# A change to a kernel

A Trainium2 kernel in raw Bass. Each change is traced through the code before it is run; then its result is given, and at the end why.

## The inputs

From the reference program:

~~~python
kernel_name = 'mk_gnn_preln_d4_gnn_r64_a2ced2'
~~~

The reference program's inputs, by name, type and shape:

~~~text
x: float32 [100000, 64]
src: int32 [50000]
dst: int32 [50000]
edge_attr_32: float32 [50000, 32]
edge_type_8: int32 [50000]
edge_weight1: float32 [50000, 1]
L0_gnn_W: float32 [64, 64]
L0_gnn_b: float32 [64]
L1_gnn_weight: float32 [8, 64, 64]
L2_gnn_q1_w: float32 [64, 64]
L2_gnn_q1_b: float32 [64]
L2_gnn_k1_w: float32 [64, 64]
L2_gnn_k1_b: float32 [64]
L2_gnn_v1_w: float32 [64, 64]
L2_gnn_v1_b: float32 [64]
L2_gnn_e1_w: float32 [32, 64]
L2_gnn_s1_w: float32 [64, 64]
L2_gnn_s1_b: float32 [64]
L2_gnn_q2_w: float32 [64, 64]
L2_gnn_q2_b: float32 [64]
L2_gnn_k2_w: float32 [64, 64]
L2_gnn_k2_b: float32 [64]
L2_gnn_v2_w: float32 [64, 64]
L2_gnn_v2_b: float32 [64]
L2_gnn_e2_w: float32 [32, 64]
L2_gnn_s2_w: float32 [64, 64]
L2_gnn_s2_b: float32 [64]
L2_gnn_skip_w: float32 [128, 64]
L2_gnn_skip_b: float32 [64]
L3_gnn_W1: float32 [64, 32]
L3_gnn_b1: float32 [32]
L3_gnn_W2: float32 [32, 64]
L3_gnn_b2: float32 [64]
~~~

## The kernel

This version passes the check below. Parts that the changes do not touch are left out, as marked.

~~~python
import numpy as np
import concourse.bass as bass
from concourse import mybir
from contextlib import ExitStack
fp32 = mybir.dt.float32
i32 = mybir.dt.int32
bf16 = mybir.dt.bfloat16
fp16 = mybir.dt.float16
ALU = mybir.AluOpType
ACT = mybir.ActivationFunctionType
AXX = mybir.AxisListType.X
P = 128
D = 64
DE = 32
MID = 32
# ... lines 16 to 19 left out
J = 16
CHUNK = P * J
STEPS = 49
# ... lines 23 to 25 left out
B = 8
T = STEPS * B
TILES = NP // P
SPARE = 2 * B
PITCH = TILES + SPARE
SLOTS = 4
DEEP = 6
COLS = STEPS * J
HUGE = 3.0e38
S = 16
STAIRS = 74 * S
HALF = S // 2
SLOT = 128
RING = 7 * 512
BLOCKS = STAIRS // S
QUARTERS = 4
WIDE = QUARTERS * P
RUNS = T // QUARTERS
# ... lines 44 to 82 left out
        self.eng, self.sem, self.n = eng, sem, 0
# ... lines 84 to 92 left out
class Room:
# ... lines 94 to 106 left out
    def sb(self, name, shape, dt=fp32):
        return self.stack.enter_context(self.nc.sbuf_tensor(f"{self.name}_{name}", shape, dt))
    def ps(self, name, shape, dt=fp32):
        return self.stack.enter_context(self.nc.psum_tensor(f"{self.name}_{name}", shape, dt))
    def sem(self, name):
        if (self.name, name) in DMA_SIGNALS or name.rstrip("0123456789") in DMA_SIGNALS:
            return self.g.keeper.enter_context(self.nc.semaphore(f"{self.name}_{name}"))
        self.sems.append(self.stack.enter_context(self.nc.semaphore(f"{self.name}_{name}")))
        return self.sems[-1]
def held(eng, sem, value, passed):
    eng.wait_ge(sem, value)
    eng.sem_inc(passed, 1)
# ... lines 119 to 121 left out
def spread(ap, width):
    return ap.unsqueeze(2).to_broadcast([ap.shape[0], ap.shape[1], width])
def each_group(row, groups):
    return row.unsqueeze(1).to_broadcast([row.shape[0], groups, row.shape[1]])
def grouped(ap, width):
    return ap.rearrange("p (g f) -> p g f", f=width)
# ... lines 128 to 130 left out
def build(nc, a, out):
    with ExitStack() as ctx:
        def keep(name, shape, dt=fp32):
            return ctx.enter_context(nc.sbuf_tensor(name, shape, dt))
        def table(name, rows, width):
            return nc.dram_tensor(name, (rows, width), fp32, kind="Internal").ap()
# ... lines 137 to 140 left out
        g.passed = ctx.enter_context(nc.semaphore("passed"))
# ... lines 142 to 155 left out
        g.same = nc.dram_tensor("same", (P, (T + S) * P), bf16, kind="Internal").ap()
        g.ident = keep("ident", [P, P])
        g.ones = keep("ones", [P, P])
        g.eps = keep("eps", [P, 1])
        g.dinv = keep("dinv", [P, PITCH])
        g.across = keep("across", [P, P])
        g.steep = keep("steep", [P, STAIRS])
# ... lines 163 to 168 left out
        with ExitStack() as early:
            def brief(name, shape, dt=fp32):
                return early.enter_context(nc.sbuf_tensor(name, shape, dt))
# ... lines 172 to 217 left out
class Graph:
    def __init__(self):
        self.w = {}
        self.edge = {}
def setw(g, name, ap):
    g.w[name] = ap
def setedge(g, name, ap):
    g.edge[name] = ap
def wide_load(eng, tile, flat, sem, shift=0):
# ... lines 227 to 230 left out
def setup(nc, g, a):
    w = g.w
    PARTS = ((0, 512), (512, 1024), (1024, STAIRS))
    with Room(nc, g, "setup") as r:
        src_i, dst_i, next_i, later_i, some_i = (r.sb(n, [P, WIDE], i32) for n in ("src_i", "dst_i", "next_i", "later_i", "some_i"))
        src, norm, jump, src_row, dst_row, high, follow = (r.sb(n, [P, WIDE]) for n in (
            "src", "norm", "jump", "src_row", "dst_row", "high", "follow"))
        diag = r.sb("diag", [P, 2, P])
        tile_no, last = r.sb("tile_no", [P, QUARTERS]), r.sb("last", [P, QUARTERS])
        last_i = r.sb("last_i", [P, QUARTERS], i32)
        step_no = r.sb("step_no", [P, STAIRS])
        past = [r.sb(f"past{q}", [P, STAIRS]) for q in range(QUARTERS)]
        ones_row, path = r.sb("ones_row", [1, STAIRS]), r.sb("path", [1, STAIRS])
# ... lines 244 to 250 stand in the diff
        path_hbm = nc.dram_tensor("path_hbm", (BLOCKS, S), fp32, kind="Internal").ap()
        ps_steep, ps_path = r.ps("ps_steep", [P, 3 * 512]), r.ps("ps_path", [P, 3 * 512])
        ps_row = [r.ps(f"ps_row{k}", [P, WIDE]) for k in range(2)]
        cleared, loaded, weights, attrs, numbered, link_s, row_made, passed, turned, taken, stepped, path_made, path_put, path_in, ends_made, ends_turned, line_put = (
            r.sem(n) for n in ("cleared", "loaded", "weights", "attrs", "numbered", "link", "row_made", "passed", "turned", "taken", "stepped",
                               "path_made", "path_put", "path_in", "ends_made", "ends_turned", "line_put"))
        turns = ((src_row, g.edge["src_row"]), (dst_row, None), (src, g.edge["src"]), (g.dst_wide, g.edge["dst"]),
                 (norm, g.edge["norm"]))
        with nc.Block() as block:
            @block.gpsimd
            def _(pool):
                nc.gpsimd.iota(step_no[:, :], pattern=[[1, STAIRS]], base=0, channel_multiplier=0,
# ... lines 263 to 265 left out
                nc.gpsimd.iota(at[:, :], pattern=[[1, S]], base=0, channel_multiplier=S,
                               allow_small_or_imprecise_dtypes=True).then_inc(numbered, 1)
                nc.gpsimd.iota(g.across[:, :], pattern=[[1, P]], base=0, channel_multiplier=0,
# ... lines 269 to 272 left out
                pool.wait_ge(cleared, 1)
                nc.gpsimd.affine_select(out=g.ident[:, :], in_=g.zeros[:, 0:P], compare_op=ALU.not_equal, fill=1.0,
                                        base=0, pattern=[[-1, P]], channel_multiplier=1).then_inc(numbered, 1)
            @block.sync
            def _(sp):
                sp.wait_ge(cleared, 1)
# ... lines 279 to 281 left out
                wide_load(sp, src_i, a["src"], loaded)
# ... lines 283 to 285 left out
                sp.dma_start(g.attr[E:P * T, :].rearrange("(p k) d -> p (k d)", p=16),
                             g.zeros[0:16, 0:(P * T - E) * DE // 16]).then_inc(attrs, 16)
                for tab in (*g.acc0, g.t0, g.x1, g.x2, g.g1, g.h1, g.g2, g.h2, g.t3, g.t4):
                    width = tab.shape[1]
                    sp.dma_start(tab.rearrange("(p t) d -> p (t d)", t=PITCH)[:, TILES * width:PITCH * width],
                                 g.zeros[:, 0:SPARE * width]).then_inc(attrs, 16)
                sp.wait_ge(row_made, 1)
                sp.dma_start(g.src_line, src[0:RUNS, :]).then_inc(line_put, 16)
# ... lines 294 to 296 left out
                sp.dma_start(edge[0:BLOCKS, :], path_hbm).then_inc(path_in, 16)
                sp.dma_start(before[1:BLOCKS, :], path_hbm[0:BLOCKS - 1, :]).then_inc(path_in, 16)
# ... lines 299 to 303 left out
            def _(dve):
# ... lines 305 to 316 left out
                v.memset(before[:, :], 0.0).then_inc(cleared, 1)
# ... lines 318 to 328 left out
                for q in range(QUARTERS):
                    v.tensor_scalar(past[q][:, :], step_no[:, :], last[:, q:q + 1], None, ALU.is_gt).then_inc(passed, 1)
# ... lines 331 to 340 left out
                link(v.tensor_copy(src[:, :], src_i[:, :]))
# ... lines 342 to 348 left out
                v.scalar_tensor_tensor(g.steep[:, :], step_no[:, :], -float(P), ps_steep[:, 0:STAIRS], ALU.mult, ALU.add)
# ... lines 350 to 361 left out
                firsts, lasts = ps_row[0][:, 0:P], ps_row[0][:, P:2 * P]
                first, final = g.dst_wide[:, 0:1], g.dst_wide[:, WIDE - 1:WIDE]
                v.tensor_scalar(g.first_first[:, :], firsts, first, None, ALU.is_equal)
                v.tensor_scalar(g.first_last[:, :], lasts, first, None, ALU.is_equal)
                v.tensor_scalar(g.last_first[:, :], firsts, final, None, ALU.is_equal)
                v.tensor_scalar(g.last_last[:, :], lasts, final, None, ALU.is_equal)
                dve.wait_ge(path_in, 32)
                link(v.tensor_tensor(node[:, :], at[:, :], edge[:, :], ALU.subtract))
                link(v.tensor_tensor(moved[:, :], edge[:, 0:1], before[:, 0:1], ALU.subtract))
                link(v.tensor_scalar(moved[:, :], moved[:, :], -float(D), float(S * D), ALU.mult, ALU.add))
                link(v.tensor_scalar(at[:, :], node[:, :], node[:, 0:1], None, ALU.subtract))
                v.tensor_scalar(g.steps[:, 0:S], edge[:, :], float(MID), None, ALU.mult)
# ... lines 374 to 379 stand in the diff
                v.tensor_scalar(g.steps[:, 2 * S:3 * S], ahead[:, :], float(SLOT), None, ALU.mult)
                link(v.tensor_scalar(edge_bank[:, :], ahead[:, :], float(HALF - 1), None, ALU.is_equal))
# ... lines 382 to 389 stand in the diff
                v.tensor_scalar(g.places[:, 0:1], edge[:, 0:1], float(D), None, ALU.mult)
                v.tensor_copy(g.places[:, 2:3], node[:, 0:1])
                v.tensor_scalar(g.places[:, 3:4], edge[:, 0:1], float(P), None, ALU.mult)
                v.tensor_scalar(g.blocks[:, 0:1], node[:, 0:1], float(MID), None, ALU.mult)
                link(v.tensor_scalar(ended[:, :], node[:, 0:1], float(S), 0.0, ALU.subtract, ALU.max))
                v.tensor_copy(g.blocks[:, 2:3], ended[:, :])
                v.tensor_scalar(g.blocks[:, 3:4], ended[:, :], float(MID), None, ALU.mult)
                v.tensor_scalar(g.blocks[:, 4:5], node[:, 0:1], float(D), None, ALU.mult)
                v.tensor_scalar(g.blocks[:, 5:6], moved[:, :], 0.0, None, ALU.max)
                link(v.tensor_copy(one_i[:, :], edge[:, S - 1:S]))
                link(v.tensor_scalar(one_i[:, :], one_i[:, :], 3, None, ALU.logical_shift_right))
                link(v.tensor_copy(need[:, :], one_i[:, :]))
                link(v.tensor_scalar(g.blocks[:, 1:2], need[:, :], 1.0, None, ALU.add))
            @block.tensor
            def _(pe):
                pe.wait_ge(passed, QUARTERS)
# ... lines 406 to 410 left out
                for lo, hi in PARTS:
                    for q in range(QUARTERS):
                        done = nc.tensor.matmul(ps_path[:, lo:hi], g.ones[0:RUNS, :], past[q][0:RUNS, lo:hi],
                                                start=(q == 0), stop=(q == QUARTERS - 1))
                done.then_inc(stepped, 1)
                pe.wait_ge(row_made, 1)
                for n, (of, _) in enumerate(turns):
                    if n >= 2:
                        pe.wait_ge(taken, n - 1)
                    for q in range(QUARTERS):
                        done = nc.tensor.transpose(ps_row[n % 2][:, q * P:q * P + RUNS], of[0:RUNS, q * P:(q + 1) * P], g.ident[0:RUNS, 0:RUNS])
                    done.then_inc(turned, 1)
# ... lines 423 to 425 left out
                nc.tensor.matmul(ps_row[0][:, P:2 * P], g.ones[:, :], diag[:, 1, :], start=True, stop=True).then_inc(ends_turned, 1)
            @block.scalar
            def _(act):
                act.wait_ge(cleared, 1)
                count = 0
                def load(dst, src):
                    act.dma_start(dst, src).then_inc(weights, 16)
# ... lines 433 to 452 left out
class Counter:
    HALVES = ((0, 512), (512, COLS))
    def __init__(self, nc, r):
# ... lines 456 to 461 left out
        self.blank = r.sb("blank", [P, 512], bf16)
        self.counts = r.ps("counts", [P, 1024])
        self.columns, self.blanked, self.hot, self.used, self.counted, self.root, self.rooted = (r.sem(n) for n in (
# ... lines 465 to 468 left out
    def split(self, dve, link, index):
        nc = self.nc
        nc.vector.memset(self.blank[:, :], 0.0).then_inc(self.blanked, 1)
# ... lines 472 to 478 left out
    def one_hot(self, dve, b):
        dve.wait_ge(self.used, b.number + 1)
        for t in range(B):
            at = bass.ds(b.number * B + t, 1)
            self.nc.vector.tensor_scalar(self.hot_part[:, b.slot, t, :], self.iota[:, 0:P], self.part_f[:, at], None, ALU.is_equal)
            last = self.nc.vector.tensor_scalar(self.hot_col[:, b.slot, t, :], self.iota[:, :], self.col_f[:, at], None, ALU.is_equal)
        last.then_inc(self.hot, 1)
    def begin(self, pe):
        pe.wait_ge(self.blanked, 1)
        for lo, hi in self.HALVES:
            self.nc.tensor.matmul(self.counts[:, lo:hi], self.blank[:, 0:P], self.blank[:, 0:hi - lo], start=True, stop=False,
                                  skip_group_check=True)
    def count(self, pe, b):
        pe.wait_ge(self.hot, b.number + 1)
# ... lines 493 to 497 left out
    def end(self, pe):
        for lo, hi in self.HALVES:
            last = self.nc.tensor.matmul(self.counts[:, lo:hi], self.blank[:, 0:P], self.blank[:, 0:hi - lo], start=False, stop=True,
                                         skip_group_check=True)
# ... lines 502 to 511 left out
def out_degrees(nc, g):
    with Room(nc, g, "deg") as r:
        counter = Counter(nc, r)
        link_s = r.sem("link")
# ... lines 516 to 537 left out
def times(nc, to, left, weight, n, start=True, stop=True):
# ... lines 539 to 547 left out
def diffusion_dense(nc, g, a):
    W = J * D
    with Room(nc, g, "dd") as r:
        x, cen, lo, hi = ([r.sb(f"{n}{k}", [P, W]) for k in range(DEEP)] for n in ("x", "cen", "t0", "base"))
        sq, hT, h0, rl = ([r.sb(f"{n}{k}", [P, W]) for k in range(2)] for n in ("sq", "hT", "h0", "rl"))
        sums, sd = r.sb("sums", [P, DEEP, J]), r.sb("sd", [P, DEEP, J])
# ... lines 554 to 559 left out
        x_free, o_free, link_s, squared, centred, summed, rooted, normed, turned, evac, product, h_made, mixed, relued, scaled, ready, cleared, lo_made, blended = (r.sem(n) for n in (
            "x_free", "o_free", "link", "squared", "centred", "summed", "rooted", "normed", "turned", "evac", "product", "h_made", "mixed", "relued", "scaled", "ready", "cleared", "lo_made", "blended"))
        with nc.Block() as block:
            @block.sync
            def _(sp):
                sp.sem_inc(x_free, DEEP)
                view = a["x"]
                def load(b):
                    sp.wait_ge(x_free, b.number + 1)
                    if isinstance(b.number, int) and b.number == STEPS - 1:
                        sp.dma_start(x[b.slot][:, LAST_FULL * D:W], g.zeros[:, LAST_FULL * D:W]).then_inc(cleared, 16)
                        sp.wait_ge(cleared, 16)
# ... lines 572 to 580 left out
            def _(dve):
                link = Link(dve, link_s)
                def centre(b):
# ... lines 584 to 586 left out
                    mean_off(nc, link, x[s][:, :], cen[s][:, :], sums[:, s, :], J).then_inc(centred, 1)
                def variance(b):
                    s = b.slot
                    dve.wait_ge(squared, b.number + 1)
                    nc.vector.tensor_reduce(sd[:, s, :], grouped(sq[s % 2][:, :], D), AXX, ALU.add).then_inc(summed, 1)
                def scale(b):
# ... lines 593 to 595 left out
                    nc.vector.tensor_tensor(grouped(cen[s][:, :], D), grouped(cen[s][:, :], D), spread(sd[:, s, :], D), ALU.mult).then_inc(normed, 1)
                def close(b):
# ... lines 598 to 601 left out
                    nc.vector.tensor_tensor(grouped(h0[s % 2][:, :], D), grouped(psH[s % 2][:, :], D), each_group(g.w["b0"][:, :], J), ALU.add).then_inc(h_made, 1)
# ... lines 603 to 608 left out
            def _(act):
                def norm(b):
                    s = b.slot
                    act.wait_ge(centred, b.number + 1)
                    if not (isinstance(b.number, int) and b.number < 2):
                        act.wait_ge(summed, b.number - 1)
                    nc.scalar.activation(sq[s % 2][:, :], cen[s][:, :], ACT.Square).then_inc(squared, 1)
                def root(b):
                    s = b.slot
                    act.wait_ge(summed, b.number + 1)
                    nc.scalar.activation(sd[:, s, :], sd[:, s, :], ACT.Sqrt, bias=g.eps[:, :], scale=1.0 / D).then_inc(rooted, 1)
                def turn(b):
# ... lines 621 to 639 left out
            def _(pe):
                def turn(b):
# ... lines 642 to 647 left out
                pipeline(pe, order=[(0, turn), (2, nothing)], slots=DEEP)
            @block.gpsimd
            def _(pool):
                pool.sem_inc(scaled, 2)
                def mix(b):
                    s = b.slot
                    at = bass.ds(b.number * J, J)
                    held(pool, h_made, b.number + 1, g.passed)
                    nc.gpsimd.tensor_tensor(grouped(lo[s][:, :], D), grouped(h0[s % 2][:, :], D), spread(g.dis[:, at], D), ALU.mult).then_inc(lo_made, 1)
                    held(pool, blended, b.number + 1, g.passed)
                    pool.sem_inc(x_free, 1)
                    held(pool, relued, b.number + 1, g.passed)
                    held(pool, lo_made, b.number + 1, g.passed)
                    pool.sem_inc(scaled, 1)
                    nc.gpsimd.tensor_tensor(hi[s][:, :], hi[s][:, :], rl[s % 2][:, :], ALU.add).then_inc(mixed, 1)
                    held(pool, mixed, b.number + 1, g.passed)
                    nc.gpsimd.tensor_tensor(grouped(hi[s][:, :], D), grouped(hi[s][:, :], D), spread(grow[:, at], D), ALU.mult).then_inc(ready, 1)
                pipeline(pool, mix, slots=DEEP)
def gather(nc, buf, table, rows, sem, groups=B):
    width = table.shape[1]
    for t in range(groups):
        nc.gpsimd.indirect_dma_start(buf[:, t * width:(t + 1) * width], None, table,
                                     bass.IndirectOffsetOnAxis(ap=rows[:, t:t + 1], axis=0)).then_inc(sem, 16)
def diffusion_edges(nc, g):
    C = B * P
    with Room(nc, g, "de") as r:
        sums = r.sb("sums", [P, (T + S) * D])
# ... lines 675 to 704 stand in the diff
                    held(pool, copied, need, g.passed)
                    held(pool, joined, need, g.passed)
                    for t in range(B):
                        j = b * B + t
                        if j >= 2:
                            held(pool, added[j % 2], 16 * (j // 2), g.passed)
                        nc.gpsimd.indirect_dma_start(g.acc0[j % 2], bass.IndirectOffsetOnAxis(ap=put[:, j:j + 1], axis=0),
                                                     sums[:, j * D:(j + 1) * D], None, compute_op=ALU.add).then_inc(added[j % 2], 16)
                for k in range(2):
                    pool.wait_ge(added[k], 16 * (T // 2))
            @block.sync
            def _(sp):
                of = g.t0.rearrange("(p t) d -> p (t d)", t=PITCH)
                line = g.src_line.rearrange("r w -> (r w)")
                def load_line(b):
                    sp.dma_start(src_rows[b % 2][:, :, :].rearrange("p b q -> p (b q)"),
                                 line[b * C:(b + 1) * C].unsqueeze(0).to_broadcast([P, C])).then_inc(src_in[b % 2], 16)
# ... lines 722 to 767 stand in the diff
                        dve.wait_ge(kept, b // 2)
                    v.tensor_tensor(same[s][:, :, :], src_rows[s][:, :, :], spread(src, P), ALU.is_equal).then_inc(same_made, 1)
                    dve.wait_ge(same_made, b + 1)
                    link(v.tensor_tensor(above[:, :, :], same[s][:, :, :], each_group(later[:, :], B), ALU.mult))
                    link(v.tensor_reduce(dup[:, :], above[:, :, :], AXX, ALU.max))
# ... lines 773 to 799 stand in the diff
                def registers(m, h, lo, tops):
                    n = HALF * len(tops)
                    regs = [nc.tensor.alloc_register(f"de_step{m}_{h}_{lo}_{k}") for k in range(n)]
                    nc.tensor.load(regs, g.opens[m:m + 1, h, lo:lo + n])
                    return [pe.snap(x, donate=True, min_val=0, max_val=tops[k // HALF]) for k, x in enumerate(regs)]
                def select(u):
                    m, h = u // 2, u % 2
# ... lines 807 to 833 stand in the diff
                for u in range(1, 2 * BLOCKS):
                    select(u)
                    expand(u - 1)
                expand(2 * BLOCKS - 1)
            @block.scalar
            def _(act):
                def turn(u):
                    act.wait_ge(picked, u + 1)
                    if u >= 2:
                        act.wait_ge(summed, u - 1)
                    nc.scalar.activation(pick[u % 2][:, :, :].rearrange("p n q -> p (n q)"), ps_pick[u % 2][:, :], ACT.Copy).then_inc(pick_copied, 1)
                def keep(n):
# ... lines 846 to 856 stand in the diff
                        keep(u // 2 - 1)
                keep(BLOCKS - 1)
def diffusion_close(nc, g):
    W = J * D
    with Room(nc, g, "dc") as r:
        base, acc = ([r.sb(f"{n}{k}", [P, W]) for k in range(SLOTS)] for n in ("base", "acc"))
        tiny = r.sb("tiny", [P, COLS])
        x_in, stored = ([r.sem(f"{n}{k}") for k in range(SLOTS)] for n in ("x_in", "stored"))
        free, link_s, ready = (r.sem(n) for n in ("free", "link", "ready"))
        with nc.Block() as block:
            @block.sync
            def _(sp):
# ... lines 869 to 875 left out
            def _(dve):
                link = Link(dve, link_s)
                link(nc.vector.tensor_scalar(tiny[:, :], g.dis[:, :], 0.05, None, ALU.mult))
                def close(b):
# ... lines 880 to 883 left out
                    nc.vector.tensor_tensor(grouped(base[s][:, :], D), grouped(base[s][:, :], D), spread(tiny[:, bass.ds(b.number * J, J)], D), ALU.mult).then_inc(ready, 1)
# ... lines 885 to 895 left out
def merge_rows(nc, g, name, msgs, base, to, alpha=None, counts=None):
    W = B * D
    with Room(nc, g, name) as r:
        hot = [r.sb(f"hot{k}", [P, S, P]) for k in range(2)]
        blank = r.sb("blank", [P, SLOT])
        local = [r.sb(f"local{k}", [P, S * SLOT]) for k in range(2)]
        win = [r.sb(f"win{k}", [P, (S + 1) * D]) for k in range(3)]
        ps = [r.ps(f"ps{k}", [P, S * SLOT]) for k in range(2)]
        base_in = [r.sem(f"base_in{k}") for k in range(3)]
        stored = r.sem("stored")
        blanked, zeroed, scaled, copied, hot_made, summed, opened, added, counted, counted_all = (r.sem(n) for n in (
            "blanked", "zeroed", "scaled", "copied", "hot_made", "summed", "opened", "added", "counted", "counted_all"))
        def ready_by(m):
            return min(STEPS, 2 * m + 2)
        with nc.Block() as block:
            @block.sync
            def _(sp):
                of = base.rearrange("(p t) d -> p (t d)", t=PITCH)
                out = to.rearrange("(p t) d -> p (t d)", t=PITCH)
                def at(m, kind):
# ... lines 916 to 918 left out
                def store(m):
# ... lines 920 to 923 left out
                    sp.dma_start(out[:, bass.ds(first, S * D)], win[m % 3][:, 0:S * D]).then_inc(stored, 16)
                for m in range(BLOCKS):
# ... lines 926 to 931 left out
                    sp.dma_start(win[m % 3][:, :], of[:, bass.ds(first, (S + 1) * D)]).then_inc(base_in[m % 3], 16)
                store(BLOCKS - 2)
                store(BLOCKS - 1)
                sp.wait_ge(stored, 16 * BLOCKS)
            @block.scalar
            def _(act):
                def copy(m):
# ... lines 939 to 941 left out
                    if alpha is not None and (m == 0 or ready_by(m) > ready_by(m - 1)):
                        act.wait_ge(scaled, ready_by(m))
                    if m >= 2:
                        act.wait_ge(summed, m - 1)
                    nc.scalar.activation(grouped(local[m % 2][:, :], SLOT)[:, :, 0:D], grouped(msgs[:, bass.ds(first, S * D)], D), ACT.Copy).then_inc(copied, 1)
                def clear(m):
# ... lines 948 to 950 left out
                    nc.scalar.activation(grouped(ps[m % 2][:, :], SLOT)[:, :, 0:width], each_group(blank[:, 0:width], S), ACT.Copy).then_inc(zeroed, 1)
                act.wait_ge(blanked, 1)
# ... lines 953 to 959 left out
            def _(pe):
                for m in range(BLOCKS):
# ... lines 962 to 964 left out
                    at = [pe.snap(x, donate=True, min_val=0, max_val=n * SLOT) for n, x in enumerate(regs)]
# ... lines 966 to 968 left out
                    for n in range(S):
                        done = nc.tensor.matmul(ps[k][:, (S - 1 - n) * SLOT:S * SLOT][:, bass.ds(at[n], SLOT)], hot[k][:, n, :], local[k][:, bass.ds(at[n], SLOT)],
# ... lines 971 to 973 left out
            def _(dve):
# ... lines 975 to 986 left out
                for m in range(BLOCKS + 1):
# ... lines 988 to 993 left out
                    if m >= 1:
                        n = m - 1
                        here = win[n % 3]
                        dve.wait_ge(base_in[n % 3], 16 * (n // 3 + 1))
                        if n >= 1:
                            reg = nc.vector.alloc_register(f"{name}_moved{n}")
                            nc.vector.load(reg, g.blocks[n:n + 1, 5:6])
                            at = dve.snap(reg, donate=True, min_val=0, max_val=S * D)
# ... lines 1002 to 1025 left out
def relation_messages(nc, g, a, msgs):
    W = B * D
    C = B * P
    with Room(nc, g, "re") as r:
# ... lines 1030 to 1034 left out
        sums, sd = r.sb("sums", [P, B]), [r.sb(f"sd{k}", [P, B]) for k in range(4)]
# ... lines 1036 to 1040 left out
        free, link_s, numbered, centred, squared, summed, rooted, turned, evac, typed, product, made = (r.sem(n) for n in (
            "free", "link", "numbered", "centred", "squared", "summed", "rooted", "turned", "evac", "typed", "product", "made"))
        tail = E - (STEPS - 1) * C
        with nc.Block() as block:
# ... lines 1045 to 1064 left out
            def _(dve):
# ... lines 1066 to 1081 left out
                def mask(b):
# ... lines 1083 to 1090 left out
                def close(b):
                    s = b.slot
                    at = slice(b.number * B, (b.number + 1) * B)
# ... lines 1094 to 1103 left out
            def _(act):
# ... lines 1105 to 1109 left out
                def turn(b):
# ... lines 1111 to 1130 left out
            def _(pe):
                def turn(b):
# ... lines 1133 to 1161 left out
def attention_scores(nc, g, name, nodes, normalise, weights, biases, dense, scores, values):
# ... lines 1163 to 1168 left out
    with Room(nc, g, name + "s") as r:
# ... lines 1170 to 1175 left out
        if normalise:
            sq = [r.sb(f"sq{k}", [P, C]) for k in range(2)]
            sums, sd = r.sb("sums", [P, 2, J]), [r.sb(f"sd{k}", [P, 2, J]) for k in range(2)]
# ... lines 1179 to 1184 left out
        with nc.Block() as block:
# ... lines 1186 to 1214 left out
            def _(pe):
                def turn(b):
# ... lines 1217 to 1229 left out
                def project(b):
# ... lines 1231 to 1234 left out
                    for to, w in ((psK, wk), (psV, wv)):
                        for h in range(2):
                            nc.tensor.matmul(to[:, h * 256:(h + 1) * 256], eaT[s % 2][:, h * P:(h + 1) * P], we[:, :], start=True, stop=False,
                                             skip_group_check=True)
                            for k in range(2):
                                j = 2 * h + k
                                last = nc.tensor.matmul(to[:, j * P:(j + 1) * P], hsT[s % 2][:, j * P:(j + 1) * P], w[:, :], start=False, stop=(k == 1),
                                                        skip_group_check=True)
# ... lines 1243 to 1259 left out
            def _(act):
# ... lines 1261 to 1268 left out
                def turn(b):
# ... lines 1270 to 1329 left out
def segment_softmax(nc, g, name, by_tile):
    with Room(nc, g, name + "m") as r:
# ... lines 1332 to 1336 left out
        both = r.sb("both", [P, 2])
        tail = r.sb("tail", [P, 1])
        two = r.sb("two", [P, 1])
        ps = r.ps("ps", [P, 2 * P])
# ... lines 1341 to 1344 left out
        link_s, spread_s, rows_s, shifted, exped = (r.sem(n) for n in ("link", "diag", "rows", "shifted", "exped"))
# ... lines 1346 to 1413 left out
def skip_dense(nc, g):
    W = J * D
    with Room(nc, g, "sk") as r:
# ... lines 1417 to 1419 left out
        sums, sd = r.sb("sums", [P, DEEP, J]), r.sb("sd", [P, DEEP, J])
# ... lines 1421 to 1522 left out
def gcn_edges(nc, g, name, nodes, acc, middle):
    W = B * MID
    LAST_BANK = 3 * 512 // SLOT
    with Room(nc, g, name) as r:
        msgs = r.sb("msgs", [P, T * MID])
        hot = [r.sb(f"hot{k}", [P, S, P]) for k in range(2)]
        blank = r.sb("blank", [P, 512], bf16)
        ring, fixed = r.ps("ring", [P, RING]), r.ps("fixed", [P, 512])
        got = [r.sem(f"got{k}") for k in range(4)]
        acc_in = r.sem("acc_in")
        arrived, blanked, hot_made, summed, added, link_s, done_made = (r.sem(n) for n in (
            "arrived", "blanked", "hot_made", "summed", "added", "link", "done_made"))
        done = [r.sb(f"done{k}", [P, S * MID]) for k in range(3)]
# ... lines 1536 to 1538 left out
        with nc.Block() as block:
# ... lines 1540 to 1553 left out
            if middle is not None:
                @block.scalar
                def _(act):
                    to = middle.rearrange("(p t) d -> p (t d)", t=PITCH)
                    for m in range(1, BLOCKS + 1):
                        if m < BLOCKS:
                            at = nc.scalar.alloc_register(f"{name}_out{m}")
# ... lines 1561 to 1570 left out
            def _(pe):
                pe.wait_ge(blanked, 1)
                for m in range(BLOCKS):
# ... lines 1574 to 1576 left out
                    of = [pe.snap(x, donate=True, min_val=0, max_val=(T - 1) * MID) for x in regs[0:S]]
# ... lines 1578 to 1585 left out
                    for n in range(S):
# ... lines 1587 to 1591 left out
                        done = nc.tensor.matmul(ring[:, bass.ds(to[n], SLOT)], hot[k][:, n, :],
# ... lines 1593 to 1724 left out
~~~

## The check

Each version is built for the chip and then run in the instruction-level simulator with its race detector on. The run must end, and the outputs must be finite and agree with the reference within bounds. A version can fail by a data race, a semaphore race, a deadlock, NaN or inf, wrong values, a read of memory that it has not written, or a refusal by the build. The simulator fills memory that was never written with NaN and refuses most reads of bytes that still belong to an earlier tile.

## Change 1, to the kernel above

~~~diff
--- before.py
+++ after.py
@@ -244,7 +244,7 @@
         at, edge, before = (r.sb(n, [P, S]) for n in ("at", "edge", "before"))
         node = r.sb("node", [P, S])
         one_i, odd_i = (r.sb(n, [P, 1], i32) for n in ("one_i", "odd_i"))
-        odd, turn = r.sb("odd", [P, 1]), r.sb("turn", [P, 1])
+        odd, turn, over, lift = r.sb("odd", [P, 1]), r.sb("turn", [P, 1]), r.sb("over", [P, 1]), r.sb("lift", [P, S])
         ends_i = r.sb("ends_i", [P, 1], i32)
         ahead, edge_bank, other_bank = (r.sb(n, [P, S]) for n in ("ahead", "edge_bank", "other_bank"))
         need, ended, moved = (r.sb(n, [P, 1]) for n in ("need", "ended", "moved"))
@@ -374,6 +374,7 @@
                 link(v.tensor_scalar(odd_i[:, :], odd_i[:, :], 1, None, ALU.bitwise_and))
                 link(v.tensor_copy(odd[:, :], odd_i[:, :]))
                 link(v.tensor_scalar(turn[:, :], odd[:, :], -2.0 * SLOT, float(SLOT), ALU.mult, ALU.add))
+                link(v.tensor_scalar(over[:, :], odd[:, :], 1024.0, None, ALU.mult))
                 link(v.tensor_scalar(odd[:, :], odd[:, :], float(RING - SLOT), None, ALU.mult))
                 v.tensor_scalar(g.steps[:, S:2 * S], at[:, :], turn[:, :], odd[:, :], ALU.mult, ALU.add)
                 link(v.tensor_scalar(ahead[:, :], edge[:, :], edge[:, 0:1], None, ALU.subtract))
@@ -382,8 +383,9 @@
                 link(v.tensor_scalar(other_bank[:, :], ahead[:, :], float(S - 1), None, ALU.is_equal))
                 link(v.tensor_tensor(edge_bank[:, :], edge_bank[:, :], other_bank[:, :], ALU.add))
                 v.tensor_scalar(g.opens[:, :, 0:HALF], grouped(ahead[:, :], HALF), float(P), None, ALU.mult)
+                link(v.tensor_scalar(lift[:, :], ahead[:, :], float(HALF), over[:, :], ALU.is_lt, ALU.mult))
                 link(v.tensor_tensor(ahead[:, :], ahead[:, :], edge_bank[:, :], ALU.subtract))
-                v.tensor_scalar(g.opens[:, :, HALF:2 * HALF], grouped(ahead[:, :], HALF), float(D), None, ALU.mult)
+                v.scalar_tensor_tensor(g.opens[:, :, HALF:2 * HALF], grouped(ahead[:, :], HALF), float(D), grouped(lift[:, :], HALF), ALU.mult, ALU.add)
                 link(v.tensor_scalar(edge_bank[:, :], edge_bank[:, :], -float(D), float(D), ALU.mult, ALU.add))
                 link(v.scalar_tensor_tensor(edge_bank[:, :], at[:, :], float(2 * D), edge_bank[:, :], ALU.mult, ALU.add))
                 v.tensor_copy(g.opens[:, :, 2 * HALF:3 * HALF], grouped(edge_bank[:, :], HALF))
@@ -675,30 +677,34 @@
         put = r.sb("put", [P, T], i32)
         src_rows = [r.sb(f"src_rows{k}", [P, B, P]) for k in range(2)]
         same = [r.sb(f"same{k}", [P, B, P], bf16) for k in range(2)]
-        later_f, later, above = r.sb("later_f", [P, P]), r.sb("later", [P, P], bf16), r.sb("above", [P, B, P], bf16)
+        later, above = r.sb("later", [P, P], bf16), r.sb("above", [P, B, P], bf16)
         dup, toward = r.sb("dup", [P, B]), r.sb("toward", [P, B])
-        blank = r.sb("blank", [P, 512], bf16)
+        blank = r.sb("blank", [P, P], bf16)
         hot = [r.sb(f"hot{k}", [P, S, P], bf16) for k in range(2)]
-        near = [r.sb(f"near{k}", [P, S * P], bf16) for k in range(2)]
+        near = [r.sb(f"near{k}", [P, S * P], bf16) for k in range(3)]
         win = [r.sb(f"win{k}", [P, (2 * S + 1) * D]) for k in range(2)]
         pick = [r.sb(f"pick{k}", [P, HALF, P]) for k in range(2)]
         ps_pick = [r.ps(f"ps_pick{k}", [P, HALF * P]) for k in range(2)]
-        ps = [r.ps(f"ps{k}", [P, S * D]) for k in range(2)]
-        src_in, same_in, win_in = ([r.sem(f"{n}{k}") for k in range(2)] for n in ("src_in", "same_in", "win_in"))
+        fixed = r.ps("fixed", [P, 512])
+        ring = r.ps("ring", [P, 3 * 512])
+        low = (ring[:, 0:512], ring[:, 1024:1536])
+        high = ring[:, 512:1024]
+        KEPT = (512 - P) // B * B
+        src_in, win_in = ([r.sem(f"{n}{k}") for k in range(2)] for n in ("src_in", "win_in"))
+        same_in = [r.sem(f"same_in{k}") for k in range(3)]
         added = [r.sem(f"added{k}") for k in range(2)]
         same_put = r.sem("same_put")
         link_s, mask, blanked, cleared, same_made, put_made, hot_made, picked, pick_copied, summed, copied, joined, kept = (r.sem(n) for n in (
             "link", "mask", "blanked", "cleared", "same_made", "put_made", "hot_made", "picked", "pick_copied", "summed", "copied", "joined", "kept"))
-        EARLY = 3 * S * D
         def ready_by(m):
             return min(STEPS, 2 * m + 2)
         with nc.Block() as block:
             @block.gpsimd
             def _(pool):
-                nc.gpsimd.affine_select(out=later_f[:, :], in_=g.ones[:, :], compare_op=ALU.is_gt, fill=0.0,
+                nc.gpsimd.affine_select(out=above[:, 0, :], in_=g.ones[:, :], compare_op=ALU.is_gt, fill=0.0,
                                         base=0, pattern=[[1, P]], channel_multiplier=-1).then_inc(mask, 1)
-                nc.gpsimd.memset(sums[:, EARLY:], 0.0).then_inc(cleared, 1)
-                held(pool, cleared, 2, g.passed)
+                nc.gpsimd.memset(win[0][:, :], 0.0)
+                nc.gpsimd.memset(win[1][:, :], 0.0).then_inc(blanked, 1)
                 for b in range(STEPS):
                     held(pool, put_made, b + 1, g.passed)
                     need = pool.value_load(g.places[2 * b + 1:2 * b + 2, 1:2], min_val=1, max_val=BLOCKS)
@@ -722,46 +728,48 @@
                 load_line(0)
                 load_line(1)
                 sp.wait_ge(blanked, 1)
-                for k in range(S * P // 512):
-                    sp.dma_start(g.same[:, T * P + k * 512:T * P + (k + 1) * 512], blank[:, :]).then_inc(same_put, 16)
-                pads = S * P // 512
-                made = 0
-                for m in range(BLOCKS):
-                    for b in range(made, ready_by(m)):
+                sp.dma_start(g.same[:, T * P:(T + S) * P].rearrange("p (s q) -> p s q", q=P), each_group(blank[:, :], S)).then_inc(same_put, 16)
+                pads = 1
+                def keep(m):
+                    for b in range(ready_by(m - 1) if m else 0, ready_by(m)):
                         sp.wait_ge(same_made, b + 1)
                         sp.dma_start(g.same[:, b * C:(b + 1) * C], same[b % 2][:, :, :].rearrange("p b q -> p (b q)")).then_inc(same_put, 16)
                         if b + 2 < STEPS:
                             load_line(b + 2)
-                    made = ready_by(m)
-                    sp.wait_ge(same_put, 16 * (pads + made))
+                    sp.wait_ge(same_put, 16 * (pads + ready_by(m)))
                     sp.sem_inc(kept, 1)
+                keep(0)
+                for m in range(BLOCKS):
                     regs = [nc.sync.alloc_register(f"de_at{m}_{k}") for k in range(2)]
                     nc.sync.load(regs[0], g.places[m:m + 1, 3:4])
                     nc.sync.load(regs[1], g.blocks[m:m + 1, 4:5])
                     at = sp.snap(regs[0], donate=True, min_val=0, max_val=(T - 1) * P)
                     tile = sp.snap(regs[1], donate=True, min_val=0, max_val=(TILES - 1) * D)
+                    if m >= 3:
+                        sp.wait_ge(picked, 2 * (m - 2))
+                    sp.dma_start(near[m % 3][:, :], g.same[:, bass.ds(at, S * P)]).then_inc(same_in[m % 3], 16)
+                    if m + 1 < BLOCKS and ready_by(m + 1) > ready_by(m):
+                        keep(m + 1)
                     if m >= 2:
                         sp.wait_ge(summed, 2 * (m - 1))
                     else:
                         sp.wait_ge(blanked, 2)
                     sp.dma_start(grouped(win[m % 2][:, D:], 2 * D)[:, :, 0:D],
                                  of[:, bass.ds(tile, S * D)].rearrange("p (t d) -> p t d", d=D)).then_inc(win_in[m % 2], 16)
-                    if m >= 2:
-                        sp.wait_ge(picked, 2 * (m - 1))
-                    sp.dma_start(near[m % 2][:, :], g.same[:, bass.ds(at, S * P)]).then_inc(same_in[m % 2], 16)
             @block.vector
             def _(dve):
                 link = Link(dve, link_s)
                 v = nc.vector
                 v.memset(blank[:, :], 0.0).then_inc(blanked, 1)
-                v.memset(win[0][:, :], 0.0)
-                v.memset(win[1][:, :], 0.0).then_inc(blanked, 1)
-                v.memset(sums[:, 0:EARLY], 0.0).then_inc(cleared, 1)
+                v.tensor_copy(fixed[:, 0:P], g.across[:, :])
+                v.tensor_copy(fixed[:, P:P + KEPT], g.edge["src"][:, 0:KEPT])
+                v.memset(sums[:, 0:D], 0.0).then_inc(cleared, 1)
+                dve.wait_ge(cleared, 1)
                 dve.wait_ge(mask, 1)
-                link(v.tensor_copy(later[:, :], later_f[:, :]))
+                link(v.tensor_copy(later[:, :], above[:, 0, :]))
                 def compare(b):
                     s = b % 2
-                    src = g.edge["src"][:, b * B:(b + 1) * B]
+                    src = fixed[:, P + b * B:P + (b + 1) * B] if (b + 1) * B <= KEPT else g.edge["src"][:, b * B:(b + 1) * B]
                     row = g.edge["src_row"][:, b * B:(b + 1) * B]
                     dve.wait_ge(src_in[s], 16 * (b // 2 + 1))
                     if b >= 2:
@@ -773,27 +781,26 @@
                     link(v.tensor_scalar(toward[:, :], row, -1.0, g.dummy_row[:, :], ALU.mult, ALU.add))
                     link(v.tensor_tensor(toward[:, :], toward[:, :], dup[:, :], ALU.mult))
                     v.tensor_tensor(put[:, b * B:(b + 1) * B], toward[:, :], row, ALU.add).then_inc(put_made, 1)
-                made = 0
+                for b in range(ready_by(0)):
+                    compare(b)
                 for m in range(BLOCKS + 1):
                     if m < BLOCKS:
-                        for b in range(made, ready_by(m)):
-                            compare(b)
-                        made = ready_by(m)
                         if m >= 2:
                             dve.wait_ge(picked, 2 * (m - 1))
-                        v.tensor_tensor(hot[m % 2][:, :, :], each_group(g.across[:, :], S), spread(g.steep[:, m * S:(m + 1) * S], P),
+                        v.tensor_tensor(hot[m % 2][:, :, :], each_group(fixed[:, 0:P], S), spread(g.steep[:, m * S:(m + 1) * S], P),
                                         ALU.is_equal).then_inc(hot_made, 1)
                     if m >= 1:
                         n = m - 1
                         reg = nc.vector.alloc_register(f"de_first{n}")
                         nc.vector.load(reg, g.places[n:n + 1, 0:1])
                         here = sums[:, bass.ds(dve.snap(reg, donate=True, min_val=0, max_val=(T - 1) * D), D)]
-                        dve.wait_ge(cleared, 1 if n < 2 else 2)
                         if n >= 1:
                             dve.wait_ge(copied, n)
                             dve.wait_ge(joined, n)
                         dve.wait_ge(summed, 2 * n + 2)
-                        v.tensor_tensor(here, here, ps[n % 2][:, 0:D], ALU.add).then_inc(joined, 1)
+                        v.tensor_tensor(here, here, low[n % 2][:, 0:D], ALU.add).then_inc(joined, 1)
+                    for b in range(ready_by(m), ready_by(m + 1)):
+                        compare(b)
             @block.tensor
             def _(pe):
                 pe.wait_ge(blanked, 1)
@@ -807,27 +814,30 @@
                     of = registers(m, h, 0, [(S - 1) * P])
                     if h == 0:
                         pe.wait_ge(hot_made, m + 1)
-                        pe.wait_ge(same_in[m % 2], 16 * (m // 2 + 1))
+                        pe.wait_ge(same_in[m % 3], 16 * (m // 3 + 1))
                     if u >= 2:
                         pe.wait_ge(pick_copied, u - 1)
                     for n in range(HALF):
-                        done = nc.tensor.matmul(ps_pick[u % 2][:, n * P:(n + 1) * P], hot[m % 2][:, h * HALF + n, :], near[m % 2][:, bass.ds(of[n], P)],
+                        done = nc.tensor.matmul(ps_pick[u % 2][:, n * P:(n + 1) * P], hot[m % 2][:, h * HALF + n, :], near[m % 3][:, bass.ds(of[n], P)],
                                                 start=True, stop=True)
                     done.then_inc(picked, 1)
                 def expand(u):
                     m, h = u // 2, u % 2
-                    both = registers(m, h, HALF, [(S - 2) * D, (2 * S - 1) * D])
+                    both = registers(m, h, HALF, [3 * 512 - 2 * D, (2 * S - 1) * D])
                     k = m % 2
                     if h == 0:
                         if m >= 2:
                             pe.wait_ge(copied, m - 1)
                             pe.wait_ge(joined, m - 1)
-                        for z in range(S * D // 512):
-                            nc.tensor.matmul(ps[k][:, z * 512:(z + 1) * 512], blank[:, 0:P], blank[:, :], start=True, stop=False, skip_group_check=True)
+                        nc.tensor.matmul(low[k], blank[:, :], each_group(blank[:, :], 4), start=True, stop=False, skip_group_check=True)
                         pe.wait_ge(win_in[k], 16 * (m // 2 + 1))
+                    else:
+                        if m >= 1:
+                            pe.wait_ge(copied, m)
+                        nc.tensor.matmul(high, blank[:, :], each_group(blank[:, :], 4), start=True, stop=False, skip_group_check=True)
                     pe.wait_ge(pick_copied, u + 1)
                     for n in range(HALF):
-                        done = nc.tensor.matmul(ps[k][:, bass.ds(both[n], 2 * D)], pick[u % 2][:, n, :], win[k][:, bass.ds(both[HALF + n], 2 * D)],
+                        done = nc.tensor.matmul(ring[:, bass.ds(both[n], 2 * D)], pick[u % 2][:, n, :], win[k][:, bass.ds(both[HALF + n], 2 * D)],
                                                 start=False, stop=(n == HALF - 1), skip_group_check=True)
                     done.then_inc(summed, 1)
                 select(0)
@@ -846,11 +856,11 @@
                     reg = nc.scalar.alloc_register(f"de_rest{n}")
                     nc.scalar.load(reg, g.places[n:n + 1, 0:1])
                     at = act.snap(reg, donate=True, min_val=0, max_val=(T - 1) * D)
-                    act.wait_ge(cleared, 1 if n < 2 else 2)
                     act.wait_ge(summed, 2 * n + 2)
-                    nc.scalar.activation(sums[:, bass.ds(at + HALF * D, HALF * D)], ps[n % 2][:, HALF * D:S * D], ACT.Copy)
+                    nc.scalar.activation(sums[:, bass.ds(at + S * D, D)], g.zeros[:, 0:D], ACT.Copy)
+                    nc.scalar.activation(sums[:, bass.ds(at + HALF * D, HALF * D)], high, ACT.Copy)
                     act.wait_ge(joined, n + 1)
-                    nc.scalar.activation(sums[:, bass.ds(at + D, (HALF - 1) * D)], ps[n % 2][:, D:HALF * D], ACT.Copy).then_inc(copied, 1)
+                    nc.scalar.activation(sums[:, bass.ds(at + D, (HALF - 1) * D)], low[n % 2][:, D:HALF * D], ACT.Copy).then_inc(copied, 1)
                 for u in range(2 * BLOCKS):
                     turn(u)
                     if u >= 2 and u % 2 == 0:
~~~

### Trace

1. Hunks in order.
   - Setup allocates `over` and `lift`. It computes `over = odd*1024` and `lift = (ahead < 8)*over`, and adds `lift` into the middle third of `g.opens`.
   - Edge buffers: `later_f` goes, `blank` shrinks to [128,128], and `near` has three slots. PSUM `ps` becomes `fixed` (1 bank) and `ring` (3 banks: `low[0]`, `high`, `low[1]`).
   - Pool: the mask goes into `above[:, 0, :]`. The `win` memsets come here with `then_inc(blanked, 1)`. The large `sums` memset and the `cleared` wait go.
   - Sync: one pad DMA, a `keep` function, and `near` loaded before `win`.
   - Vector: copies into `fixed`, `sums[:, 0:D]` cleared, and compares moved behind the join.
   - Tensor: `near[m % 3]`, separate openings of `low` and `high`, and targets in `ring`.
   - Scalar: zeroes one further tile and copies from `high` and `low`.

2. Setup arithmetic. Does `over` read `odd` before it is rewritten? `link(v.tensor_scalar(over...` stands before the rewrite, on the same engine. `lift` reads `ahead` before `ahead - edge_bank`. For an odd block, ahead 0 gives 1024, and ahead 7 gives 6*64+1024 = 1408, so the 128 columns end at 1536. Ahead 8 gives 512, and ahead 15 gives 14*64 = 896, ending at 1024. For an even block, ahead 7 gives 384, ending at 512. No write crosses a bank, and the largest value equals the new bound `3 * 512 - 2 * D` = 1408. How `odd` starts is left out, but it drives the block-parity `turn`, so it reads as the block's parity.

3. PSUM space: `ps_pick` takes 4 banks, `fixed` 1 and `ring` 3, which is 8 of 8. SBUF gains 4096 bytes for `near` and loses 512 + 768, so growth is small. The total cannot be formed from the printed lines.

4. `fixed` operands. KEPT = 384//8*8 = 384. Compare b=47 reads columns 128+376 to 512, and b=48 goes to `g.edge["src"]`. Each Vector instruction has one PSUM input only (`fixed`), the other being `src_rows` or `g.steep` in SBUF. That respects the PSUM page of the Trainium skill, where a second PSUM tensor input is read as zeros. The writes are fp32. The copies precede the memset that increments `cleared`, and `dve.wait_ge(cleared, 1)` closes the same-engine read. No other engine touches that bank.

5. Mask: Pool writes `above[:, 0, :]` and increments `mask`. Vector waits on it, copies into `later` under `link`, and only then lets compare overwrite `above`. That is ordered.

6. The semaphore `blanked`. Before, both increments came from Vector: `blank` first, then `win[1]`, so value 1 meant `blank` was cleared. Now Vector has `v.memset(blank[:, :], 0.0).then_inc(blanked, 1)` and Pool has `nc.gpsimd.memset(win[1][:, :], 0.0).then_inc(blanked, 1)`. Is one ordered behind the other? Pool's stream is `affine_select`, memset, memset, with no wait in the printed lines. Vector's memset of `blank` stands first among the printed lines of its block and waits on nothing from Pool. They are independent.

7. Waiters on `blanked`. Sync issues `load_line(0)`, `load_line(1)`, then `sp.wait_ge(blanked, 1)`, then a DMA whose source is `blank`. Value 1 can come from Pool alone, with Vector's memset not done, and then the pad DMA reads an unwritten `blank`. Nothing earlier on Sync depends on Vector. `pe.wait_ge(blanked, 1)` has the same fault, although `blank` is first used by PE in `expand(0)`, after `hot_made`, which follows Vector's memset. The wait for 2 before the first `win` loads needs both increments and is sound.

8. Might such a mixed count be tolerable, since the old `cleared` also had two engines? There Scalar's `wait_ge(cleared, 1)` came after `turn` had waited on `picked`. That came from PE after `hot_made`, hence after Vector's increment, so the threshold was already met on every schedule. Sync has no such chain here. Timing favours Vector, because 128 bf16 columns are far shorter than Pool's select and two 2112-column memsets. Time is not an order, though, and the overview page says engines synchronise only through semaphores.

9. `sums` coverage. Vector clears tile 0. Block n writes tiles at+8 to at+15, at+1 to at+7, and zero at at+16; its first tile was filled by the previous block, which starts at most 16 tiles earlier. The last zero ends at (391+17)*64 = (T+S)*D, in bounds. The join waits on `copied` n.

10. Banks of `ring`. `edge` advances by 0 or 1 per step, as `node = at - edge` on a path suggests. So tiles n<8 have ahead ≤ 7 and the first half touches only `low[k]`. The second half opens `high` after `copied >= m`, when Scalar has read it for block m-1. `low[k]` is reopened after `copied` and `joined` reach m-1. Vector reads `low` while Scalar reads `high`, and Scalar reads `low` after `joined`. No two engines share a bank.

11. Opening matmul: the output is [128,512] and the moving operand is [128,4,128] with a zero step. The counts agree at 512. Whether the builder demands equal ranks is not shown, and the Trainium skill does not say.

12. Progress.
    - `near[m]` is issued before `keep(m+1)`. `keep(m+1)` needs compares that follow join m-1, which needs `expand(2m-1)`, which follows `select(2m)`, which needs `near[m]`: already issued.
    - `kept` reaches 25 at m=24, and compare 48 needs 24.
    - Slot reuse: `near` at m=3 waits `picked` 2, that is, block 0.
    - `expand(2m+1)` waits `copied` m, from `keep(m-1)` behind Scalar's `turn(2m)`; together these need `picked` 2m+1, from `select(2m)` earlier on PE, `summed` 2m and `joined` m. No cycle appears.

13. DRAM: block m's window ends by tile 16m+15, and `keep(m+1)` writes from tile 16m+16, so they are disjoint. The pad and the first two batches are all counted at 16*(1+2).

14. Weighing: the only fault found is the threshold 1 on `blanked`, which two unordered increments can meet. It appears at the start of `diffusion_edges` on every schedule as a missing order. The pad DMA's read of `blank` is then also unordered with its memset, so a report as a data race is the neighbouring possibility. The forecast is a semaphore race.

Verdict before the run: it fails with a semaphore race (chance of passing: 13 in 100).

### Result

The version failed with a semaphore race.

~~~text
SemaphoreRace: PE (I-6969) waits for semaphore $170 de_blanked >= 1, which can be met by DVE (I-5513) (incremented it to 1) and also by Pool (I-1879) (incremented it to 2): on hardware the wait may pass after either.
~~~

## Trying a fix

Steps 6 and 7 found this fault. `$170 de_blanked >= 1` is PE's wait; DVE I-5513 is the `blank` memset and raises it to 1, Pool I-1879 is the `win[1]` memset and raises it to 2. A repair must give Pool's memsets a semaphore of their own.

~~~diff
--- before.py
+++ after.py
@@ -695,4 +695,5 @@
         added = [r.sem(f"added{k}") for k in range(2)]
         same_put = r.sem("same_put")
+        wiped = r.sem("wiped")
         link_s, mask, blanked, cleared, same_made, put_made, hot_made, picked, pick_copied, summed, copied, joined, kept = (r.sem(n) for n in (
             "link", "mask", "blanked", "cleared", "same_made", "put_made", "hot_made", "picked", "pick_copied", "summed", "copied", "joined", "kept"))
@@ -704,6 +705,6 @@
                 nc.gpsimd.affine_select(out=above[:, 0, :], in_=g.ones[:, :], compare_op=ALU.is_gt, fill=0.0,
                                         base=0, pattern=[[1, P]], channel_multiplier=-1).then_inc(mask, 1)
-                nc.gpsimd.memset(win[0][:, :], 0.0)
-                nc.gpsimd.memset(win[1][:, :], 0.0).then_inc(blanked, 1)
+                nc.gpsimd.memset(win[0][:, :], 0.0).then_inc(wiped, 1)
+                nc.gpsimd.memset(win[1][:, :], 0.0).then_inc(wiped, 1)
                 for b in range(STEPS):
                     held(pool, put_made, b + 1, g.passed)
@@ -754,5 +755,5 @@
                         sp.wait_ge(summed, 2 * (m - 1))
                     else:
-                        sp.wait_ge(blanked, 2)
+                        sp.wait_ge(wiped, 2)
                     sp.dma_start(grouped(win[m % 2][:, D:], 2 * D)[:, :, 0:D],
                                  of[:, bass.ds(tile, S * D)].rearrange("p (t d) -> p t d", d=D)).then_inc(win_in[m % 2], 16)
~~~

Only Vector now raises `blanked`, so the waits of Sync and PE for 1 mean that `blank` is cleared. `wiped` reaches 2 only after both `win` memsets, before either window is loaded. The new risks are one more semaphore in a room whose total is partly left out, and a second fault behind the first, in the `ring` banks or the `sums` coverage. The orders traced there hold, so a pass is likely. Chance of passing: 83 in 100.

The patched version passed the check.

The pass confirms that the shared `blanked` was the fault; the patched version was not run on a chip. The patch cures it and keeps all else of the change. "A repair must give Pool's memsets a semaphore of their own" is too strong: `mask`, which Pool alone raises, could count them, with Sync waiting for its total.

## Why change 1 failed

Where every increment adds 1 and the threshold is not already met on every schedule, a wait for at least a count tells which work is done only if every increment that it did not count is ordered after the wait, or after the increments that it counted. The message reports the case in which Pool's increment, which the wait for 1 need not count, is ordered after neither. Before the change both increments stood on Vector, `blank` first, and that engine's order protected the waits for 1.

On a chip the named PE wait is covered: PE first uses `blank` in `expand(0)`, behind `hot_made`, later on Vector. `sp.wait_ge(blanked, 1)` has no such cover. Were Pool first, the pad DMA could read `blank` before its memset and put stale bytes in `g.same` (not run; Vector's shorter memset makes it improbable).

The trace in hindsight. Steps 6 and 7 decided it and hold.

The patched version keeps the rest of change 1, so its pass settles for the build and simulator step 11's doubt over the opening matmul's shapes, step 3's unformed SBUF total, and the ordering in steps 9, 10, 12 and 13. Step 2 rested on left-out lines for how `odd` starts. Step 10 took from part of the path code that `edge` advances by 0 or 1. The data race that step 14 named as a neighbour has the same cause and is absent from the patched version.

To carry over. When a memset moves to another engine together with its `then_inc`, list every increment of that semaphore by engine and test each wait below the total: where a threshold relied on one engine's order, order the other engine's increment after the wait or after the counted ones, give it another semaphore, or wait for the total.
